# A change to a kernel

A Trainium2 kernel in raw Bass. Each change is traced through the code before it is run; then its result is given, and at the end why.

## The reference

~~~python
import numpy as np
import jax
import jax.numpy as jnp
def _softmax(x, axis=-1):
    return jax.nn.softmax(x, axis=axis)
def _gelu(x):
    return jax.nn.gelu(x, approximate=True)
def _silu(x):
    return jax.nn.silu(x)
def _sigmoid(x):
    return jax.nn.sigmoid(x)
def _layernorm(x, axis=-1, eps=1e-05):
    m = jnp.mean(x, axis=axis, keepdims=True)
    v = jnp.var(x, axis=axis, keepdims=True)
    return (x - m) / jnp.sqrt(v + eps)
def _scatter_add(tgt, idx, src, axis=0):
    return tgt.at[idx].add(src)
def _segment_sum(src, seg, n):
    return jax.ops.segment_sum(src, seg, n)
kernel_name = 'mk_xattn_ffn_d1_seqx_r4_fa3e8d'
def setup_inputs(seed: int=0):
    np.random.seed(seed)
    _w = jnp.asarray
    def _rec_inputs():
        import jax
        import jax.numpy as jnp
        _rk = jax.random.key(seed)
        x = -0.0002928 + 1 * jax.random.normal(jax.random.fold_in(_rk, 1), (8, 256, 512), jnp.float32)
        _lenS = 256 - jax.random.randint(jax.random.fold_in(_rk, 7), (8,), 0, max(1, 256 // 4) + 1, jnp.int32)
        _lenS2 = 256 - jax.random.randint(jax.random.fold_in(_rk, 8), (8,), 0, max(1, 256 // 4) + 1, jnp.int32)
        fside_S2_0 = -0.00337071 + 1.01897 * jax.random.normal(jax.random.fold_in(_rk, 11), (256,), jnp.float32)
        _ctx_2048P = jax.random.normal(jax.random.fold_in(_rk, 12), (8, 16, 512), jnp.float32)
        _ctx_2048c = jax.random.dirichlet(jax.random.fold_in(_rk, 512), 0.3 * jnp.ones((16,), jnp.float32), (8, 256))
        _ctx_2048t = jnp.einsum('bsk,bkd->bsd', _ctx_2048c, _ctx_2048P)
        _ctx_2048t = _ctx_2048t * jax.lax.rsqrt(jnp.mean(jnp.square(_ctx_2048t)) + 1e-12) * 0.953939
        ctx_2048 = 0.000675642 + 1.00031 * (_ctx_2048t + 0.3 * jax.random.normal(jax.random.fold_in(_rk, 612), (8, 256, 512), jnp.float32))
        return (x, fside_S2_0, ctx_2048)
    x, fside_S2_0, ctx_2048 = _rec_inputs()
    def _L0_xattn_setup():
        import jax, jax.numpy as jnp
        import numpy as np
        key = jax.random.key(seed)
        ks = jax.random.split(key, 5)
        B, D, L, NH = (2, 256, 512, 8)
        H = D // NH
        return {'v': jax.random.normal(ks[0], (B, D, L), jnp.float32), 'k': jax.random.normal(ks[1], (H, L), jnp.float32) * 0.1, 'bias': jax.random.normal(ks[2], (D,), jnp.float32), 'x1': jax.random.normal(ks[3], (B, D, L), jnp.float32), 'x2': jax.random.normal(ks[4], (B, D, L), jnp.float32), 'num_heads': NH}
    _L0_xattn_all = _L0_xattn_setup()
    _L0_xattn_in = {k: v for k, v in _L0_xattn_all.items() if k in ('k',)}
    del _L0_xattn_all
    def _L0_ffn_setup():
        import jax, jax.numpy as jnp
        import numpy as np
        HIDDEN = 512
        N_EXPERTS = 8
        N_SHARED = 2
        TOP_K = 2
        MOE_FF = 352
        SHARED_FF = N_SHARED * MOE_FF
        SCALE = 2.5
        BATCH, SEQ = (2, 256)
        key = jax.random.key(seed)
        ks = jax.random.split(key, 8)
        s = 0.02
        return {'hidden_states': jax.random.normal(ks[0], (BATCH, SEQ, HIDDEN), jnp.float32), 'gate_w': jax.random.normal(ks[1], (N_EXPERTS, HIDDEN), jnp.float32) * s, 'shared_wg': jax.random.normal(ks[2], (SHARED_FF, HIDDEN), jnp.float32) * s, 'shared_wu': jax.random.normal(ks[3], (SHARED_FF, HIDDEN), jnp.float32) * s, 'shared_wd': jax.random.normal(ks[4], (HIDDEN, SHARED_FF), jnp.float32) * s, 'exp_wg': jax.random.normal(ks[5], (N_EXPERTS, MOE_FF, HIDDEN), jnp.float32) * s, 'exp_wu': jax.random.normal(ks[6], (N_EXPERTS, MOE_FF, HIDDEN), jnp.float32) * s, 'exp_wd': jax.random.normal(ks[7], (N_EXPERTS, HIDDEN, MOE_FF), jnp.float32) * s}
    _L0_ffn_all = _L0_ffn_setup()
    _L0_ffn_in = {k: v for k, v in _L0_ffn_all.items() if k in ('gate_w', 'shared_wg', 'shared_wu', 'shared_wd', 'exp_wg', 'exp_wu', 'exp_wd')}
    del _L0_ffn_all
    return {'x': x, 'fside_S2_0': fside_S2_0, 'ctx_2048': ctx_2048, 'L0_xattn_k': _L0_xattn_in['k'], 'L0_ffn_gate_w': _L0_ffn_in['gate_w'], 'L0_ffn_shared_wg': _L0_ffn_in['shared_wg'], 'L0_ffn_shared_wu': _L0_ffn_in['shared_wu'], 'L0_ffn_shared_wd': _L0_ffn_in['shared_wd'], 'L0_ffn_exp_wg': _L0_ffn_in['exp_wg'], 'L0_ffn_exp_wu': _L0_ffn_in['exp_wu'], 'L0_ffn_exp_wd': _L0_ffn_in['exp_wd']}
def reference(x, fside_S2_0, ctx_2048, L0_xattn_k, L0_ffn_gate_w, L0_ffn_shared_wg, L0_ffn_shared_wu, L0_ffn_shared_wd, L0_ffn_exp_wg, L0_ffn_exp_wu, L0_ffn_exp_wd):
    import jax
    import jax.numpy as jnp
    def _L0_xattn_ref(v, k, bias, x1, x2, num_heads):
        import jax, jax.numpy as jnp
        import numpy as np
        B, D, L = v.shape
        H = D // num_heads
        fft_size = 2 * L
        vr = v.reshape(B, H, num_heads, L)
        x1r = x1.reshape(B, H, num_heads, L)
        x2r = x2.reshape(B, H, num_heads, L)
        kv = vr[:, :, :, None, :] * x2r[:, :, None, :, :]
        k_f = jnp.fft.rfft(k.astype(jnp.float32), n=fft_size)
        y = jnp.fft.irfft(jnp.fft.rfft(kv, n=fft_size) * k_f[None, :, None, None, :], n=fft_size)[..., :L]
        skip = bias.astype(jnp.float32).reshape(H, num_heads)[None, :, :, None, None]
        y = y + kv * skip
        out = jnp.einsum('bhijl,bhil->bhjl', y, x1r)
        return out.reshape(B, D, L)
    def _L0_ffn_ref(hidden_states, gate_w, shared_wg, shared_wu, shared_wd, exp_wg, exp_wu, exp_wd):
        import jax, jax.numpy as jnp
        import numpy as np
        HIDDEN = 512
        N_EXPERTS = 8
        N_SHARED = 2
        TOP_K = 2
        MOE_FF = 352
        SHARED_FF = N_SHARED * MOE_FF
        SCALE = 2.5
        BATCH, SEQ = (2, 256)
        B, S, D = hidden_states.shape
        T = B * S
        xf = hidden_states.reshape(T, D)
        scores = jax.nn.sigmoid(xf @ gate_w.T)
        topk_w, topk_idx = jax.lax.top_k(scores, TOP_K)
        topk_w = topk_w / (topk_w.sum(axis=-1, keepdims=True) + 1e-20)
        topk_w = topk_w * SCALE
        shared_out = jax.nn.silu(xf @ shared_wg.T) * (xf @ shared_wu.T) @ shared_wd.T
        h = jax.nn.silu(jnp.einsum('td,efd->etf', xf, exp_wg)) * jnp.einsum('td,efd->etf', xf, exp_wu)
        all_out = jnp.einsum('etf,edf->etd', h, exp_wd)
        picked = all_out[topk_idx, jnp.arange(T)[:, None]]
        routed_out = (topk_w[..., None] * picked).sum(axis=1)
        return (shared_out + routed_out).reshape(B, S, D)
    x = x + _L0_xattn_ref(_layernorm(x, axis=-1), L0_xattn_k, fside_S2_0, ctx_2048, ctx_2048, 8)
    x = x + _L0_ffn_ref(_layernorm(x, axis=-1), L0_ffn_gate_w, L0_ffn_shared_wg, L0_ffn_shared_wu, L0_ffn_shared_wd, L0_ffn_exp_wg, L0_ffn_exp_wu, L0_ffn_exp_wd)
    return x
_drawn_inputs = setup_inputs
def setup_inputs(seed=0):
    import zlib
    import numpy as np
    out = dict(_drawn_inputs(seed))
    spreads = {}
    factors = {'L0_ffn_gate_w': 5.244,
     'L0_ffn_shared_wg': 5.792,
     'L0_ffn_shared_wu': 5.672,
     'L0_ffn_shared_wd': 5.672,
     'L0_ffn_exp_wg': 4.618,
     'L0_ffn_exp_wu': 4.499,
     'L0_ffn_exp_wd': 4.514}
    for name, (base, spread) in spreads.items():
        noise = np.random.default_rng([zlib.crc32(name.encode()), seed]).standard_normal(out[name].shape)
        drawn = base * np.exp(spread * noise) if base else spread * noise
        out[name] = jnp.asarray(drawn.astype(out[name].dtype))
    for name, factor in factors.items():
        out[name] = (out[name] * factor).astype(out[name].dtype)
    return out
~~~

## The kernel

This version passes the check below. Parts that the changes do not touch are left out, as marked.

~~~python
from contextlib import ExitStack
import concourse.bass as bass
from concourse import mybir
ALU = mybir.AluOpType
ACT = mybir.ActivationFunctionType
AX_X = mybir.AxisListType.X
F32 = mybir.dt.float32
F16 = mybir.dt.float16
I32 = mybir.dt.int32
U32 = mybir.dt.uint32
P = 128
B, S, L = 8, 256, 512
NH = 8
H = S // NH
LB = L // P
HG = 8
G = H // HG
RG = HG * NH
TG = B * RG
Q = TG // P
T = B * S
COLS = B * NH * NH
E = 8
FF = 352
FK = -(-FF // P)
SFF = 704
SM = -(-SFF // P)
HALF = SFF % P
SH_GU = LB * 2 * SFF
SH_W = SH_GU + SM * L
SH_PIECE = 1024
SH_PIECES = -(-SH_W // SH_PIECE)
EX_W = 2 * LB * FF + FK * L
EX_PARTS = 4
EX_PIECE = EX_W // EX_PARTS
TILES = 2 * T // P + E - 1
# ... lines 37 to 42 stand in the diff
WS = 256.0
SLOTS = -(-TILES // RING) * RING
CONST_W = 4 * P + 20 + SLOTS + Q + 1
KREV = L + P
SPLITS = 3
DVE_LOWS = (0, 1, 3, 5, 7, 9, 11) + tuple(range(2 * HG - 2, H, 2))
DOWN_AT = SM
def xattn_moe(nc, x, ctx, ctx_hidden, skip, krev, gate_w, shared_w, expert_w, consts, table0, zeros, out):
    split_filters = nc.dram_tensor("split_filters", [H, 2 * KREV], F16).ap()
    filters = bass.AP(split_filters.tensor, 0, [[2 * KREV, H], [1, P], [KREV, 2], [1, L]])
    first_filter = bass.AP(krev.tensor, krev.offset, [[1, P], [1, L]])
# ... lines 54 to 61 stand in the diff
        def sem(name):
            return stack.enter_context(nc.semaphore(name))
        ps = stack.enter_context(nc.psum_tensor("banks", [P, 8, 512], F32))
        arena = sb("arena", [P, E * EX_W], F32)
        place = [0]
        def carve(words):
            place[0] += words
            return arena[:, place[0] - words:place[0]]
        kv = [carve(LB * COLS) for _ in range(2)]
        kvh = [carve(LB * COLS // 2).bitcast(F16) for _ in range(SPLITS)]
        kvl = [carve(LB * COLS // 2).bitcast(F16) for _ in range(SPLITS)]
# ... lines 73 to 75 left out
        filt_raw = carve(L).bitcast(F16)
        filt = [carve(L).bitcast(F16) for _ in range(2)]
        ctx_tok = carve(Q * L).rearrange("p (q l) -> p q l", q=Q)
        x_tok2 = carve(Q * L).rearrange("p (q l) -> p q l", q=Q)
        filt_all = prod[0:H, 0:KREV]
        filt_split = prod[0:H, KREV:2 * KREV].bitcast(F16)
        place[0] = E * EX_W - SH_W
        shared_gu = carve(SH_GU)
        shared_d = carve(SH_W - SH_GU)
        gu_h, gu_l = shared_gu[:, 0:SH_GU // 2].bitcast(F16), shared_gu[:, SH_GU // 2:SH_GU].bitcast(F16)
        d_n = SH_W - SH_GU
# ... lines 87 to 93 stand in the diff
        silu = sb("silu", [P, 512], F32)
        hm = sb("hm", [P, 512], F32)
        skipped = [hm, silu]
        hTh = sb("hTh", [P, SM, TG], F16)
        hTl = sb("hTl", [P, SM, TG], F16)
        stages = sb("stages", [P, 2 * EX_PIECE], F32)
        stage = [stages[:, 0:EX_PIECE], stages[:, EX_PIECE:2 * EX_PIECE],
                 x_tok[1].rearrange("p q l -> p (q l)")[:, 0:EX_PIECE], mixT[:, 0:EX_PIECE]]
        early = {1: 3 * EX_W, 2: 4 * EX_W, 4: 5 * EX_W}
        order = [0, 2, 1] + list(range(3, E))
        def raw_piece(e, c):
            if e in early:
                return arena[:, early[e] + c * EX_PIECE:early[e] + (c + 1) * EX_PIECE]
            return stage[c]
        def high_done(e, c):
# ... lines 109 to 117 stand in the diff
        minus_half = con[:, 4 * P + 8:4 * P + 12]
        first_row = con[:, 4 * P + 12:4 * P + 20]
# ... lines 120 to 122 left out
        tok_ids = sb("tok_ids", [P, Q], I32)
        skip_col = sb("skip_col", [P, G], F32)
        gate_raw = sb("gate_raw", [P, LB * E], F32)
        gate_h = sb("gate_h", [P, LB * E], F16)
        gate_l = sb("gate_l", [P, LB * E], F16)
# ... lines 128 to 137 left out
        picked = sb("picked", [P, Q + 1, E], F16)
        masks16 = sb("masks16", [P, 2 * P], F16)
        before16, ones16 = masks16[:, 0:P], masks16[:, P:2 * P]
        rank = sb("rank", [P, Q, E], F32)
# ... lines 142 to 148 stand in the diff
        next_row = sb("next_row", [P, E], F32)
        n_i = sb("n_i", [1, E], I32)
        n_f = sb("n_f", [1, E], F32)
        n_end = sb("n_end", [1, E], F32)
        pad_row = sb("pad_row", [P, E], I32)
        past, past_n = (mixT[0:1, EX_PIECE + i * SLOTS * E:EX_PIECE + (i + 1) * SLOTS * E]
                        .rearrange("p (t e) -> p t e", e=E) for i in range(2))
        t_start = mixT[0:1, EX_PIECE + 2 * SLOTS * E:EX_PIECE + 2 * SLOTS * E + SLOTS]
        t_exp = sb("t_exp", [1, SLOTS], F32)
        t_row = sb("t_row", [1, SLOTS], F32)
        tile_row = sb("tile_row", [1, SLOTS], I32)
        tile_w = sb("tile_w", [1, SLOTS], I32)
        tile_need = sb("tile_need", [1, SLOTS], I32)
        tile_prev = sb("tile_prev", [1, SLOTS], I32)
        turned_rows = xf.rearrange("p t a c -> p (t a c)").bitcast(F32)
        x2 = x_tok2.rearrange("p q l -> p (q l)")
        hidden = [t.rearrange("p m c -> p (m c)").bitcast(F32)[:, TG:TG + SH_PIECE] for t in (hTh, hTl)]
        shared_stage = [turned_rows[:, 0:SH_PIECE], turned_rows[:, SH_PIECE:2 * SH_PIECE],
                        x2[:, 0:SH_PIECE], x2[:, SH_PIECE:2 * SH_PIECE], stage[0][:, 0:SH_PIECE],
                        stage[1][:, 0:SH_PIECE], x2[:, 0:SH_PIECE], hidden[0], hidden[1]]
        ids = [sb(f"ids{i}", [P, 2], I32) for i in range(RING)]
        xg = [normed[:, i, :].bitcast(F16).rearrange("p (a t) -> p a t", t=P) for i in range(RING)]
        yg = [turned_rows[:, i * L:(i + 1) * L] for i in range(RING)]
        by_token, by_hidden = ([t[:, EX_PIECE + i * FK * P:EX_PIECE + (i + 1) * FK * P].bitcast(F16) for i in range(2)]
                               for t in (x_tok[1].rearrange("p q l -> p (q l)"), mixT))
        whole = (FK - 1) * P
        hm_tail = slice(FK * P - FF + whole, FK * P)
# ... lines 176 to 195 left out
        early_in = {e: [sem(f"early_in{e}{c}") for c in range(EX_PARTS)] for e in early}
        init_done = sem("init_done")
# ... lines 198 to 204 stand in the diff
        added = [sem(f"added{i}") for i in range(2)]
        kv_ready = sem("kv_ready")
# ... lines 207 to 225 left out
        xf_high = sem("xf_high")
        xf_low = sem("xf_low")
        xf_in = sem("xf_in")
# ... lines 229 to 233 left out
        pair_ready = sem("pair_ready")
# ... lines 235 to 288 left out
        def turn_bank(name, g, k):
            n = sum(len(list(turns_of(*w))) for w in turn_order[:turn_order.index((name, g))])
            return bank[6 + (n + k) % 2]
# ... lines 292 to 317 left out
        def shared_piece(i, down, gate_up):
            if i >= DOWN_AT:
                return down[:, (i - DOWN_AT) * SH_PIECE:(i - DOWN_AT + 1) * SH_PIECE]
# ... lines 321 to 328 left out
        pieces_after = [[divmod(i, EX_PARTS) for i in range(3 * EX_PARTS + sum(split_after[:m]),
                                                            3 * EX_PARTS + sum(split_after[:m + 1]))]
                        for m in range(SM)]
# ... lines 332 to 334 left out
        def _(sp):
# ... lines 336 to 342 left out
            def load_context(g):
                sp.wait_ge(skip_done, Q * g)
                load_rows(ctx_tok, ctx_rows[g], ctx_in[g])
# ... lines 346 to 351 left out
            def load_shared(i):
                if i == DOWN_AT:
                    sp.dma_start(shared_raw(i)[:, L:SH_PIECE], shared_w[:, L:SH_PIECE]).then_inc(shared_in[i], 16)
                    for copy in range(2):
                        sp.dma_start(shared_raw(i)[copy * HALF:(copy + 1) * HALF, 0:L], shared_w[0:HALF, 0:L]
                                     ).then_inc(shared_in[i], 16)
                    return
                if i >= DOWN_AT:
                    sp.dma_start(shared_raw(i), shared_w[:, (i - DOWN_AT) * SH_PIECE:(i - DOWN_AT + 1) * SH_PIECE]
                                 ).then_inc(shared_in[i], 16)
                    return
                for half in range(shared_loads(i)):
                    at = shared_w.offset + d_n + half * (SFF - HALF) + i * P
                    sp.dma_start(as_piece(shared_raw(i), i)[:, :, half, :],
                                 bass.AP(shared_w.tensor, at, [shared_w.ap[0], [2 * SFF, LB], [1, P]])
                                 ).then_inc(shared_in[i], 16)
            def load_piece(e, c):
                done = early_in[e][c] if e in early else stage_in[c]
                sp.dma_start(raw_piece(e, c), expert_w[bass.ds(e, 1), :, c * EX_PIECE:(c + 1) * EX_PIECE]
# ... lines 371 to 376 left out
            def turn_rows(g):
                if g > 0:
                    sp.wait_ge(gu_ready, SM * g)
# ... lines 380 to 386 stand in the diff
                    sp.dma_start(x_tok[0][b2 * RG:(b2 + 1) * RG, 2 * half:2 * half + 2, :],
                                 x_rows[0].rearrange("(q t) r l -> t r q l", t=2)[b2][:, 2 * half:2 * half + 2, :]
# ... lines 389 to 395 left out
            sp.dma_start(gate_raw[:], gate_w).then_inc(small_in, 16)
            load_rows(ctx_tok, ctx_rows[0], ctx_in[0])
# ... lines 398 to 405 stand in the diff
            load_shared(1)
            load_shared(2)
# ... lines 408 to 423 left out
            for g in range(1, G):
# ... lines 425 to 442 left out
                elif g == 2:
                    sp.wait_ge(base_stored, 32)
                    load_rows(x_tok[0], x_rows[3], x_in[3])
                for h in range(5, HG + 2):
                    if s0 + h < H:
# ... lines 448 to 454 stand in the diff
            load_piece(0, 2)
            sp.wait_ge(mix_done, H)
# ... lines 457 to 465 left out
            sp.wait_ge(rows_sent, 16 * 2 * Q * (G - 1))
            load_expert(4)
# ... lines 468 to 491 stand in the diff
            def turn_hidden(t, slot):
                if not isinstance(t, int) or t >= 2:
# ... lines 494 to 499 left out
                sp.dma_start(by_hidden[slot].rearrange("p (a t) -> p a t", t=P), by_token[slot], transpose=True
                             ).then_inc(hidden_in[slot], 16)
# ... lines 502 to 527 left out
            sp.wait_ge(init_done, 48)
# ... lines 529 to 531 left out
        def _(pool):
            def outer(s, tiles=None):
# ... lines 534 to 539 left out
                for lb in range(LB):
                    a = slice(lb * B, (lb + 1) * B)
                    nc.gpsimd.tensor_tensor(
                        kv[s % 2][:, lb * COLS:(lb + 1) * COLS].rearrange("p (b j i) -> p b j i", i=NH, j=NH),
                        v[:, a, None, :].to_broadcast(shape), c[:, a, :, None].to_broadcast(shape),
                        ALU.mult).then_inc(kv_ready, 1)
            def first_inverse_root(half):
                q = slice(2 * half, 2 * half + 2)
                pool.wait_ge(first_var, half + 1)
                nc.gpsimd.tensor_tensor(rstd[:, q], var_eps[:, q], minus_half[:, q], ALU.pow).then_inc(first_rstd, 1)
            def low_parts(s):
                if s not in DVE_LOWS:
                    pool.wait_ge(kvh_ready, s + Q)
                    for lb in range(LB):
                        c = slice(lb * COLS, (lb + 1) * COLS)
# ... lines 555 to 558 left out
                nc.gpsimd.tensor_tensor(rstd[:], var_eps[:], minus_half, ALU.pow).then_inc(rstd_ready, 1)
            def place(q, k):
                return bass.IndirectOffsetOnAxis(ap=row[:, q, k:k + 1], axis=0)
# ... lines 562 to 576 stand in the diff
                                        shared_piece(i, d_h, gu_h), ALU.subtract).then_inc(shared_l, 1)
            def expert_low(e, c):
                pool.wait_ge(piece_h, high_done(e, c))
                at, raw = e * (2 * EX_W) + c * EX_PIECE, raw_piece(e, c)
                for i in range(2):
                    w = slice(i * EX_PIECE // 2, (i + 1) * EX_PIECE // 2)
                    last = nc.gpsimd.tensor_tensor(experts[:, at + EX_W:at + EX_W + EX_PIECE][:, w], raw[:, w],
                                                   experts[:, at:at + EX_PIECE][:, w], ALU.subtract)
                last.then_inc(piece_l_pool, 1)
            pool.wait_ge(const_in, 16)
            first_inverse_root(0)
            first_inverse_root(1)
            pool.wait_ge(cT_in[0], 16)
            pool.wait_ge(tokT_done, Q)
# ... lines 591 to 593 left out
            for g in range(G):
                s0 = g * HG
                for h in range(HG):
# ... lines 597 to 599 left out
                        pool.wait_ge(cT_in[g + 1], 16)
                    if s0 + h + 2 < H:
# ... lines 602 to 609 stand in the diff
                        inverse_root(2 * g + 1)
                    for i in pieces_at.get((g, h), ()):
                        piece(i)
                if g == 0:
# ... lines 614 to 625 stand in the diff
                    pool.wait_ge(added[1 - slot % 2], other)
                pool.sem_inc(pool_passed, 1)
                if own is not None:
                    pool.wait_ge(added[slot % 2], own)
                pool.sem_inc(pool_passed, 1)
                pool.wait_ge(base_stored, 32 * G)
                nc.gpsimd.indirect_dma_start(
                    out=out, out_offset=bass.IndirectOffsetOnAxis(ap=ids[slot][:, 0:1], axis=0),
                    in_=yg[slot], in_offset=None, compute_op=ALU.add).then_inc(added[slot % 2], 16)
            def before_of(t):
                return pool.value_load(tile_prev[0:1, bass.ds(t, 1)], min_val=16, max_val=16 * TILES)
# ... lines 637 to 648 left out
        def _(pe):
# ... lines 650 to 680 left out
            def prepare(g, tiles=range(Q)):
                for q in tiles:
                    t = take()
                    pe.wait_ge(v_ready, Q * g + q + 1)
                    transpose_tile(t, lambda lb: normed[:, q, lb * P:(lb + 1) * P], tokT_ready)
# ... lines 686 to 693 left out
            def logits(g):
                turn[0] += Q
                t = take()
                pe.wait_ge(xf_in, 16 * Q * (g + 1))
# ... lines 698 to 713 left out
            def gate_up(g, m, banks=(GATE, UP), ahead=0):
                pe.wait_ge(hm_done, SM * g + m + 1 - ahead)
# ... lines 716 to 736 left out
            def down(g, q, first=0, end=SM):
                if q >= 2 and g < G - 1 and first == 0:
                    pe.wait_ge(base_ready, Q * g + q - 1)
                if q == 0:
                    pe.wait_ge(hm_done, SM * (g + 1) + (1 if g < G - 1 else 0))
                    pe.wait_ge(hl_ready, SM * (g + 1) - 1)
                    down_products(g, q, end=SM - 1)
                    pe.wait_ge(hl_ready, SM * (g + 1))
# ... lines 745 to 835 left out
            def tile_gate_up(t, slot, n, w):
                pe.wait_ge(rows_in[slot], 16 * n)
# ... lines 838 to 852 left out
            def tile_down(t, slot, n, w):
                if n is None:
                    pe.wait_ge(r_hl, t + 1)
                else:
                    pe.wait_ge(hidden_in[slot], 16 * n)
# ... lines 858 to 895 left out
        def _(act):
# ... lines 897 to 907 left out
            def first_filter_high():
                act.wait_ge(first_filt_in, 16)
                nc.scalar.activation(filt[0][:, 0:L].rearrange("p (t l) -> p t l", t=1),
                                     backward(filt_raw.bitcast(F32), 1), ACT.Copy, scale=WS).then_inc(first_filt_high, 1)
# ... lines 912 to 925 left out
            def layer_norm(src, done, tiles=range(Q)):
                for q in tiles:
                    nc.scalar.activation(normed[:, q, :], src[:, q, :], ACT.Identity, bias=shift[:, q:q + 1],
# ... lines 929 to 933 left out
            def turned(g, tiles=range(Q)):
                if g >= 2:
                    act.wait_ge(mix_done, HG * (g - 1))
                for q in tiles:
                    act.wait_ge(tokT_ready, Q * g + q + 1)
                    nc.scalar.copy(vT[g % 2].rearrange("p (a t) -> p a t", a=LB)[:, :, q * P:(q + 1) * P],
                                   turn_bank("prep", g, q).rearrange("p (a t) -> p a t", a=LB)
                                   ).then_inc(tokT_done, 1)
            def feed_norm(g):
# ... lines 943 to 956 stand in the diff
                                     ACT.Sigmoid, scale=1 / WS).then_inc(score_ready, 1)
            def gated(g, m, gate=GATE):
                act.wait_ge(gu_ready, SM * g + m + 1)
                p = slice(0, HALF if half_tile(m) else P)
                nc.scalar.activation(silu[p, :], gate[p, :], ACT.Silu, scale=1 / WS).then_inc(silu_ready, 1)
                act.wait_ge(hm_done, SM * g + m + 2)
                if g > 0:
                    act.wait_ge(down_ready, Q * g)
                elif m == 2:
                    act.wait_ge(shared_l, SH_PIECES)
                nc.scalar.copy(hTh[p, bass.ds(m, 1), :].rearrange("p o t -> p (o t)"), hm[p, :]).then_inc(hh_ready, 1)
            def expert(e, *parts):
                for c in parts or range(EX_PARTS):
                    high = experts[:, e * (2 * EX_W) + c * EX_PIECE:e * (2 * EX_W) + (c + 1) * EX_PIECE]
                    if e == 3 and c == 0:
                        act.wait_ge(piece_l_pool, EX_PARTS)
                    elif e == 4 and c == 0:
                        act.wait_ge(piece_l, low_count(2))
                    elif e == 5 and c == 0:
# ... lines 976 to 980 left out
                    nc.scalar.activation(high, raw_piece(e, c), ACT.Copy, scale=WS).then_inc(piece_h, 1)
            def expert_for_pool(e, c):
                act.wait_ge(early_in[e][c], 16)
                raw = raw_piece(e, c)
                at = e * (2 * EX_W) + c * EX_PIECE
                nc.scalar.activation(experts[:, at:at + EX_PIECE], raw, ACT.Copy, scale=WS)
                nc.scalar.activation(raw, raw, ACT.Copy, scale=WS).then_inc(piece_h, 1)
            def shared(i):
                act.wait_ge(shared_in[i], 16 * shared_loads(i))
                raw = shared_raw(i)
                nc.scalar.activation(shared_piece(i, d_h, gu_h), as_piece(raw, i), ACT.Copy, scale=WS)
                nc.scalar.activation(raw, raw, ACT.Copy, scale=WS).then_inc(piece_h, 1)
            act.wait_ge(filt_all_in, 16)
            nc.scalar.activation(filt_split[:, 0:KREV], filt_all, ACT.Copy, scale=WS).then_inc(filt_split_h, 1)
            nc.scalar.activation(filt_all, filt_all, ACT.Copy, scale=WS).then_inc(filt_split_h, 1)
# ... lines 996 to 1005 left out
            nc.scalar.activation(gate_h[:], gate_raw[:], ACT.Copy, scale=WS).then_inc(gate_split_h, 1)
# ... lines 1007 to 1067 left out
            def tile_silu(t):
                act.wait_ge(r_gate, t + 1)
                nc.scalar.activation(silu[:, 0:FF], bank[0][:, 0:FF], ACT.Silu, scale=1 / WS).then_inc(r_silu, 1)
            def tile_out(t, slot, n):
                act.wait_ge(ids_in[slot], 16 * n)
                act.wait_ge(r_down, t + 1)
                if n > 1 if isinstance(n, int) else True:
                    act.wait_ge(added[slot % 2], 16 * ((RING // 2) * (n - 2) + slot // 2 + 1))
                nc.scalar.activation(yg[slot], bank[4], ACT.Copy, scale=ids[slot][:, 1:2].bitcast(F32)
                                     ).then_inc(r_y, 1)
            def tile_high(t, slot, n):
                act.wait_ge(r_hm, t + 1)
                if not isinstance(n, int) or n > 0:
                    act.wait_ge(hidden_in[slot], 16 * n)
                nc.scalar.copy(by_token[slot][:, 0:FK * P], hm[:, 0:FK * P]).then_inc(r_hh, 1)
            def tile_turned_high(t, slot):
                act.wait_ge(r_hT, t - (TILES - TURNED_LAST) + 1)
                nc.scalar.copy(by_hidden[slot][:, 0:FK * P], bank[3][:, 0:FK * P]).then_inc(r_hh, 1)
# ... lines 1086 to 1108 left out
        def _(dve):
            steps = [0]
            def link(*ins):
                for i in ins:
                    i.then_inc(dve_step, 1)
                    steps[0] += 1
                dve.wait_ge(dve_step, steps[0])
# ... lines 1116 to 1125 left out
            def first_shift_by(half):
                q = slice(2 * half, 2 * half + 2)
                dve.wait_ge(first_rstd, half + 1)
                nc.vector.scalar_tensor_tensor(out=shift[:, q], in0=meanvar[:, q, 0], scalar=-1.0, in1=rstd[:, q],
                                               op0=ALU.mult, op1=ALU.mult).then_inc(first_shift, 1)
# ... lines 1131 to 1137 left out
            def first_outer(q):
# ... lines 1139 to 1145 left out
                for b in range(pairs_of):
                    a = slice(pairs_of * q + b, None, B)
                    last = nc.vector.tensor_tensor(to[:, :, b], v[:, :, b, None, :].to_broadcast(shape),
                                                   c[:, a, :, None].to_broadcast(shape), ALU.mult)
# ... lines 1150 to 1162 left out
            def products(s, h, g, blocks=range(LB)):
                if s > 0:
                    dve.wait_ge(mix_done, s)
                for n in blocks:
                    dve.wait_ge(conv_ready, LB * s + n + 1)
                    c = heads(cT[g % 2])[:, n * B:(n + 1) * B, h * NH:(h + 1) * NH]
                    nc.vector.tensor_tensor(
                        prod[:, n * COLS:(n + 1) * COLS].rearrange("p (b j i) -> p b j i", i=NH, j=NH),
                        bank[n].rearrange("p (b j i) -> p b j i", i=NH, j=NH),
                        c[:, :, None, :].to_broadcast([P, B, NH, NH]), ALU.mult).then_inc(prod_done, 1)
# ... lines 1173 to 1177 left out
            def tile_moments(src, tiles):
                link(*[nc.vector.bn_stats(stats[:, q, :], src[:, q, :]) for q in tiles])
            def moments(src, tiles=range(Q)):
                tile_moments(src, tiles)
                link(*[nc.vector.bn_aggr(meanvar[:, q, :], stats[:, q, :]) for q in range(Q)])
                nc.vector.tensor_scalar(var_eps[:], meanvar[:, :, 1], EPS, None, ALU.add).then_inc(var_ready, 1)
            def shift_by(done):
                nc.vector.scalar_tensor_tensor(out=shift[:], in0=meanvar[:, :, 0], scalar=-1.0, in1=rstd[:],
                                               op0=ALU.mult, op1=ALU.mult).then_inc(done, 1)
# ... lines 1187 to 1192 left out
            def skip_product(g, q):
                if q >= 2:
                    dve.wait_ge(skipsum_ready, Q * g + q - 1)
                if g > 0:
                    dve.wait_ge(hl_ready, SM * (g - 2) + 4 + q // 2 if g > 1 else 1 + q // 2)
                dve.wait_ge(v_ready, Q * g + q + 1)
                dve.wait_ge(ctx_in[g], 32)
                nc.vector.scalar_tensor_tensor(out=skipped[q % 2][:], in0=ctx_tok[:, q, :], scalar=skip_col[:, g:g + 1],
                                               in1=normed[:, q, :], op0=ALU.mult, op1=ALU.mult).then_inc(skip_ready, 1)
            def skip_term(g, q):
                dve.wait_ge(skipsum_ready, Q * g + q + 1)
                t, r = turn_bank("skip", g, q), x_tok[g % 3][:, q, :]
                link(nc.vector.tensor_tensor(t, t, ctx_tok[:, q, :], ALU.mult))
                nc.vector.tensor_tensor(r, t, r, ALU.add).then_inc(skip_done, 1)
            def feed_low(g, tiles=range(Q)):
# ... lines 1208 to 1214 stand in the diff
                link(*[nc.vector.max(top[:, q, :], score[:, q, :]) for q in range(Q)])
                link(*[nc.vector.max_index(topi[:, q, :], top[:, q, :], score[:, q, :]) for q in range(Q)])
                link(nc.vector.tensor_copy(topf[:], topi[:, :, 0:2]))
                shape = [P, Q, 2, E]
                for k in range(2):
# ... lines 1220 to 1222 left out
                    link(i)
                nc.vector.tensor_tensor(picked[:, 0:Q, :], onehot[:, :, 0, :], onehot[:, :, 1, :], ALU.add
                                        ).then_inc(picked_ready, 1)
# ... lines 1226 to 1232 stand in the diff
                                             next_row[:, None, :].to_broadcast([P, Q, E]), ALU.add))
                nc.vector.tensor_tensor(next_row[:], next_row[:], t[:, Q * E:(Q + 1) * E], ALU.add
                                        ).then_inc(rank_used, 1)
                for k in range(2):
                    i = nc.vector.tensor_tensor(rankhot[:, :, k, :], onehot[:, :, k, :], rank[:], ALU.mult)
                    link(i)
                link(nc.vector.tensor_reduce(rowf[:], rankhot[:], AX_X, ALU.add))
                link(nc.vector.tensor_copy(row[:], rowf[:]),
                     nc.vector.tensor_scalar(pad_row[:], next_row[:], part_no, None, ALU.add),
                     nc.vector.tensor_scalar(tok_ids[:], row_base, float(RG * g), None, ALU.add),
                     nc.vector.tensor_tensor(wsum[:], top[:, :, 0], top[:, :, 1], ALU.add))
# ... lines 1244 to 1252 stand in the diff
                link(nc.vector.tensor_scalar(n_i[:], n_f[:], float(P - 1), None, ALU.add))
                link(nc.vector.tensor_scalar(n_i[:], n_i[:], P.bit_length() - 1, None, ALU.arith_shift_right))
                link(nc.vector.tensor_copy(n_f[:], n_i[:]))
                link(nc.vector.tensor_tensor_scan(n_end[:], ones[0:1, 0:E], n_f[:], 0.0, ALU.mult, ALU.add))
                shape = [1, SLOTS, E]
                link(nc.vector.tensor_tensor(past[:], tile_no[:, :, None].to_broadcast(shape),
                                             n_end[:, None, :].to_broadcast(shape), ALU.is_ge))
                link(nc.vector.tensor_tensor(past_n[:], past[:], n_f[:, None, :].to_broadcast(shape), ALU.mult),
                     nc.vector.tensor_reduce(t_exp[:], past[:], AX_X, ALU.add))
                link(nc.vector.tensor_reduce(t_start, past_n[:], AX_X, ALU.add),
                     nc.vector.scalar_tensor_tensor(out=t_row[:], in0=t_exp[:], scalar=float(EROWS // P), in1=tile_no,
                                                    op0=ALU.mult, op1=ALU.add))
                link(nc.vector.tensor_tensor(t_row[:], t_row[:], t_start, ALU.subtract),
                     nc.vector.tensor_scalar(tile_w[:], t_exp[:], float(E - 1), float(2 * EX_W), ALU.min, ALU.mult))
                link(nc.vector.tensor_scalar(t_start, t_exp[:], float(E - 1), None, ALU.min),
                     nc.vector.tensor_scalar(tile_prev[:], tile_no, 1.0, None, ALU.add))
                follows = slice(1, SLOTS)
                link(nc.vector.tensor_scalar(tile_need[:], t_start, 1.0, float(EX_PARTS), ALU.max, ALU.mult),
                     nc.vector.tensor_tensor(t_exp[:, follows], t_exp[:, follows], t_start[:, 0:SLOTS - 1], ALU.is_equal),
                     nc.vector.tensor_scalar(tile_prev[:], tile_prev[:], 1, None, ALU.arith_shift_right))
                link(nc.vector.tensor_copy(t_start, tile_prev[:]))
                link(nc.vector.tensor_tensor(t_start[:, follows], t_start[:, follows], t_exp[:, follows], ALU.subtract))
                link(nc.vector.tensor_scalar(tile_prev[:], t_start, 16.0, None, ALU.mult))
                nc.vector.tensor_scalar(tile_row[:], t_row[:], float(E * EROWS // P), float(P), ALU.min, ALU.mult
                                        ).then_inc(tiles_ready, 1)
            def gated(g, m, up=UP):
                dve.wait_ge(silu_ready, SM * g + m + 1)
                if not isinstance(m, int) or SM * g + m > 0:
                    dve.wait_ge(hl_ready, SM * g + m)
                p = slice(0, HALF if half_tile(m) else P)
                if half_tile(m):
                    up = GATE[HALF:2 * HALF, :]
                nc.vector.scalar_tensor_tensor(out=hm[p, :], in0=up, scalar=1 / WS, in1=silu[p, :], op0=ALU.mult,
                                               op1=ALU.mult).then_inc(hm_done, 1)
                dve.wait_ge(hh_ready, SM * g + m + 1)
                one = "p o t -> p (o t)"
                low = hTh[HALF:2 * HALF, 0:1, :] if half_tile(m) else hTl[p, bass.ds(m, 1), :]
                nc.vector.tensor_tensor(low.rearrange(one), hm[p, :], hTh[p, bass.ds(m, 1), :].rearrange(one), ALU.subtract
                                        ).then_inc(hl_ready, 1)
            def add_shared(g, q):
                dve.wait_ge(down_ready, Q * g + q + 1)
                r = x_tok[g % 3][:, q, :]
                nc.vector.scalar_tensor_tensor(out=r, in0=down_bank(g, q), scalar=1 / WS, in1=r, op0=ALU.mult,
                                               op1=ALU.add).then_inc(base_ready, 1)
            def mixed(g):
                for q in range(Q):
# ... lines 1299 to 1305 left out
                    nc.vector.scalar_tensor_tensor(out=r, in0=turn_bank("out", g, q), scalar=1 / WS, in1=r,
                                                   op0=ALU.mult, op1=ALU.add).then_inc(x1_done, 1)
# ... lines 1308 to 1312 left out
            def expert_piece(e, c):
                at = e * (2 * EX_W) + c * EX_PIECE
                dve.wait_ge(piece_h, high_done(e, c))
                nc.vector.scalar_tensor_tensor(
                    out=experts[:, bass.ds(at + EX_W, EX_PIECE)], in0=raw_piece(e, c), scalar=WS,
                    in1=experts[:, bass.ds(at, EX_PIECE)], op0=ALU.mult, op1=ALU.subtract).then_inc(piece_l, 1)
# ... lines 1319 to 1349 left out
            for h in range(1, HG):
# ... lines 1351 to 1358 left out
                elif h == 3:
                    dve.wait_ge(gate_split_h, 1)
                    nc.vector.scalar_tensor_tensor(out=gate_l[:], in0=gate_raw[:], scalar=WS, in1=gate_h[:],
                                                   op0=ALU.mult, op1=ALU.subtract).then_inc(gate_split_l, 1)
# ... lines 1363 to 1440 left out
            ups = (UP, bank[1])
            for m in range(SM):
# ... lines 1443 to 1452 stand in the diff
            add_shared(G - 1, 1)
            for e, c in pieces_last[2:]:
                expert(e, c)
            def tile_gated(t):
# ... lines 1457 to 1460 left out
                nc.vector.scalar_tensor_tensor(out=hm[:, 0:whole], in0=bank[1][:, 0:whole], scalar=1 / WS,
                                               in1=silu[:, 0:whole], op0=ALU.mult, op1=ALU.mult)
                nc.vector.scalar_tensor_tensor(out=hm[:, hm_tail], in0=bank[1][:, whole:FF], scalar=1 / WS,
                                               in1=silu[:, whole:FF], op0=ALU.mult, op1=ALU.mult).then_inc(r_hm, 1)
            def tile_low(t, slot):
                dve.wait_ge(r_hm, t + 1)
                dve.wait_ge(r_hh, t + 1)
                nc.vector.tensor_tensor(by_token[slot][:, FK * P:2 * FK * P], hm[:, 0:FK * P],
                                        by_token[slot][:, 0:FK * P], ALU.subtract).then_inc(r_hl, 1)
            def tile_turned_low(t, slot):
                dve.wait_ge(r_hh, t + 1)
                nc.vector.tensor_tensor(by_hidden[slot][:, FK * P:2 * FK * P], bank[3][:, 0:FK * P],
                                        by_hidden[slot][:, 0:FK * P], ALU.subtract).then_inc(r_hl, 1)
            nc.vector.tensor_scalar(hm[:, whole:FK * P - FF + whole], iota8[:, 0:1].to_broadcast([P, FK * P - FF]),
                                    0.0, None, ALU.mult)
# ... lines 1476 to 1492 left out
def constants():
    import numpy as np
    con = np.zeros((P, CONST_W), np.float32)
# ... lines 1496 to 1503 left out
    con[:, c + 12:c + 20] = np.arange(E) * EROWS
# ... lines 1505 to 1507 left out
    table = np.zeros((TROWS, 2), np.int32)
    table[:, 0] = T + np.arange(TROWS) % P
    return con, table, np.zeros((P, L), np.float32)
def kernel(x, fside_S2_0, ctx_2048, L0_xattn_k, L0_ffn_gate_w, L0_ffn_shared_wg, L0_ffn_shared_wu, L0_ffn_shared_wd,
# ... lines 1512 to 1524 left out
    con, table, zeros = constants()
# ... lines 1526 to 1550 left out
~~~

## The check

Each version is built for the chip and then run in the instruction-level simulator with its race detector on. The run must end, and the outputs must be finite and agree with the reference within bounds. A version can fail by a data race, a semaphore race, a deadlock, NaN or inf, wrong values, a read of memory that it has not written, or a refusal by the build. The simulator fills memory that was never written with NaN and refuses most reads of bytes that still belong to an earlier tile.

## Change 1, to the kernel above

~~~diff
--- before.py
+++ after.py
@@ -37,6 +37,8 @@
 TURNED_LAST = 2
 EROWS = T + P
 TROWS = E * EROWS + P
+ROW_W = 2 * L + 16
+SLOT = slice(2 * L, 2 * L + 4)
 RING = 4
 EPS = 1e-5
 ROUTE_SCALE = 2.5
@@ -54,8 +56,8 @@
     x_rows = x.rearrange("b (g r) l -> g b r l", r=RG)
     ctx_rows = ctx.rearrange("b (g r) l -> g b r l", r=RG)
     out_rows = out[0:T, :].rearrange("(b g r) l -> g b r l", b=B, g=G)
-    pair_rows = nc.dram_tensor("pair_rows", [TROWS, 2 * L], F16).ap()
-    table = nc.dram_tensor("pair_table", [TROWS, 2], I32).ap()
+    pair_rows = nc.dram_tensor("pair_rows", [TROWS, ROW_W], F16).ap()
+    no_pair = table0[0:P, :].bitcast(F16)
     with ExitStack() as stack:
         def sb(name, shape, dt):
             return stack.enter_context(nc.sbuf_tensor(name, shape, dt))
@@ -87,7 +89,8 @@
         d_h, d_l = shared_d[:, 0:d_n // 2].bitcast(F16), shared_d[:, d_n // 2:d_n].bitcast(F16)
         experts = arena[:, :].bitcast(F16)
         x_tok = [sb(f"x_tok{i}", [P, Q, L], F32) for i in range(2)] + [x_tok2]
-        normed = sb("normed", [P, Q, L], F32)
+        normed_rows = sb("normed", [P, Q * ROW_W // 2], F32)
+        normed = normed_rows[:, 0:Q * L].rearrange("p (q l) -> p q l", q=Q)
         mixT = sb("mixT", [P, LB * TG], F32)
         xf = sb("xf", [P, 2, LB, TG], F16)
         xfh, xfl = xf[:, 0], xf[:, 1]
@@ -109,9 +112,9 @@
             return SH_PIECES + order.index(e) * EX_PARTS + c + 1
         def low_count(e):
             return EX_PARTS * (e if e > 1 else 1)
-        kept = [b.bitcast(F16).rearrange("p (q t l) -> p q t l", q=Q, t=2)
-                for b in (stages[:, 0:Q * L], stages[:, 0:Q * L], ctx_tok.rearrange("p q l -> p (q l)"),
-                          normed.rearrange("p q l -> p (q l)"))]
+        kept_in = [stages[:, 0:Q * ROW_W // 2]] * (G - 1) + [normed_rows[:, :]]
+        kept = [b.bitcast(F16).rearrange("p (q w) -> p q w", q=Q) for b in kept_in]
+        first_slot = [b.rearrange("p (q w) -> p q w", q=Q)[:, :, L:L + 2] for b in kept_in]
         con = sb("con", [P, CONST_W], F32)
         ident, block8, before, ones = (con[:, i * P:(i + 1) * P] for i in range(4))
         iota8 = con[:, 4 * P:4 * P + 8]
@@ -142,7 +145,7 @@
         rankhot = sb("rankhot", [P, Q, 2, E], F32)
         rowf = sb("rowf", [P, Q, 2], F32)
         row = sb("row", [P, Q, 2], I32)
-        pair = sb("pair", [P, Q, 2, 2], I32)
+        second_slot = sb("second_slot", [P, Q, 2], F32)
         wsum = sb("wsum", [P, Q], F32)
         winv = sb("winv", [P, Q], F32)
         wtop = sb("wtop", [P, Q, 2], F32)
@@ -198,7 +201,7 @@
         base_stored = sem("base_stored")
         rows_sent = sem("rows_sent")
         pads_sent = sem("pads_sent")
-        pairs_stored = sem("pairs_stored")
+        slots_moved = sem("slots_moved")
         ids_in = [sem(f"ids_in{i}") for i in range(RING)]
         rows_in = [sem(f"rows_in{i}") for i in range(RING)]
         hidden_in = [sem(f"hidden_in{i}") for i in range(2)]
@@ -380,7 +383,7 @@
                 for q in range(Q):
                     sp.wait_ge(xf_low, Q * g + q + 1)
                     sp.dma_start(xf[:, :, :, q * P:(q + 1) * P].rearrange("p t a c -> p (t a) c"),
-                                 kept[g][:, q].rearrange("p t l -> p (t l)"), transpose=True).then_inc(xf_in, 16)
+                                 kept[g][:, q, 0:2 * L], transpose=True).then_inc(xf_in, 16)
             sp.dma_start(filt_all, krev).then_inc(filt_all_in, 16)
             for half in range(2):
                 for b2 in range(2):
@@ -398,8 +401,8 @@
             sp.wait_ge(filt_stored, 16)
             load_filter(1)
             load_rows(x_tok[1], x_rows[1], x_in[1])
-            sp.dma_start(table, table0).then_inc(init_done, 16)
-            sp.dma_start(pair_rows[E * EROWS:TROWS, :], zeros.bitcast(F16)).then_inc(init_done, 16)
+            sp.dma_start(pair_rows[E * EROWS:TROWS, SLOT], no_pair).then_inc(init_done, 16)
+            sp.dma_start(pair_rows[E * EROWS:TROWS, 0:2 * L], zeros.bitcast(F16)).then_inc(init_done, 16)
             sp.dma_start(out[T:T + P, :], zeros).then_inc(init_done, 16)
             load_hidden(1)
             load_shared(0)
@@ -448,7 +451,7 @@
                         load_filter(s0 + h)
                     if g == 1 and h == HG - 1:
                         load_context(2)
-            sp.wait_ge(rows_sent, 16 * 2 * Q * 2)
+            sp.wait_ge(rows_sent, 16 * 2 * Q * (G - 1))
             load_piece(0, 0)
             load_piece(0, 1)
             sp.wait_ge(base_stored, 32 * 2)
@@ -468,24 +471,24 @@
             sp.wait_ge(pair_ready, G)
             for e in range(E):
                 r = sp.value_load(pad_row[0:1, e:e + 1], min_val=0, max_val=TROWS - P)
-                sp.dma_start(pair_rows[bass.ds(r, P), :], kept[G - 1][:, 0].rearrange("p t l -> p (t l)")
-                             ).then_inc(pads_sent, 16)
+                sp.dma_start(pair_rows[bass.ds(r, P), 0:2 * L], kept[G - 1][:, 0, 0:2 * L]).then_inc(pads_sent, 16)
+                sp.dma_start(pair_rows[bass.ds(r, P), SLOT], no_pair).then_inc(pads_sent, 16)
             load_expert(5)
             def row_of(t):
                 return sp.value_load(tile_row[0:1, bass.ds(t, 1)], min_val=0, max_val=TROWS - P)
             def load_tile(t, slot):
-                sp.dma_start(xg[slot], pair_rows[bass.ds(row_of(t), P), :], transpose=True).then_inc(rows_in[slot], 16)
+                sp.dma_start(xg[slot], pair_rows[bass.ds(row_of(t), P), 0:2 * L], transpose=True
+                             ).then_inc(rows_in[slot], 16)
             def load_ids(t, slot):
-                sp.dma_start(ids[slot][:], table[bass.ds(row_of(t), P), :]).then_inc(ids_in[slot], 16)
+                sp.dma_start(ids[slot][:].bitcast(F16), pair_rows[bass.ds(row_of(t), P), SLOT]).then_inc(ids_in[slot], 16)
             sp.wait_ge(tiles_ready, 1)
-            sp.wait_ge(pads_sent, 16 * E)
+            sp.wait_ge(pads_sent, 16 * 2 * E)
             sp.wait_ge(rows_sent, 16 * 2 * Q * G)
             load_tile(0, 0)
             load_tile(1, 1)
             load_expert(6)
             load_tile(2, 2)
             load_tile(3, 3)
-            sp.wait_ge(pairs_stored, 16 * 2 * Q * G)
             for t in range(RING):
                 load_ids(t, t)
             load_expert(E - 1)
@@ -562,15 +565,15 @@
             def send_rows(g):
                 pool.wait_ge(pair_ready, g + 1)
                 pool.wait_ge(xf_low, Q * (g + 1))
-                for q in range(Q):
-                    for k in range(2):
-                        nc.gpsimd.indirect_dma_start(out=pair_rows, out_offset=place(q, k), in_=kept[g][:, q].rearrange("p t l -> p (t l)"),
+                for k in range(2):
+                    if k == 1:
+                        pool.wait_ge(rows_sent, 16 * Q * (2 * g + 1))
+                        nc.gpsimd.tensor_copy(first_slot[g].bitcast(I32), second_slot[:].bitcast(I32)
+                                              ).then_inc(slots_moved, 1)
+                        pool.wait_ge(slots_moved, g + 1)
+                    for q in range(Q):
+                        nc.gpsimd.indirect_dma_start(out=pair_rows, out_offset=place(q, k), in_=kept[g][:, q],
                                                      in_offset=None).then_inc(rows_sent, 16)
-            def send_pairs():
-                for q in range(Q):
-                    for k in range(2):
-                        nc.gpsimd.indirect_dma_start(out=table, out_offset=place(q, k), in_=pair[:, q, k, :],
-                                                     in_offset=None).then_inc(pairs_stored, 16)
             def piece(i):
                 pool.wait_ge(piece_h, i + 1)
                 nc.gpsimd.tensor_tensor(shared_piece(i, d_l, gu_l), as_piece(shared_raw(i), i),
@@ -602,8 +605,6 @@
                         outer(s0 + h + 2)
                     if g == 0 and h == 2:
                         inverse_root(1)
-                    elif h == 0 and g >= 2:
-                        send_pairs()
                     elif g > 0 and h == 1:
                         inverse_root(2 * g)
                     elif 0 < g < G - 1 and h == 4:
@@ -614,12 +615,10 @@
                     pool.wait_ge(init_done, 48)
                 else:
                     send_rows(g - 1)
-            send_pairs()
             inverse_root(2 * G - 1)
             for c in range(EX_PARTS):
                 expert_low(1, c)
             send_rows(G - 1)
-            send_pairs()
             def add_tile(t, slot, own, other):
                 pool.wait_ge(r_y, t + 1)
                 if other is not None:
@@ -943,14 +942,14 @@
                 act.wait_ge(shift_ready, g + 1)
                 if g == 0:
                     act.wait_ge(shared_l, 6)
-                elif g == 1:
-                    act.wait_ge(rows_sent, 16 * 2 * Q)
+                elif g < G - 1:
+                    act.wait_ge(rows_sent, 16 * 2 * Q * g)
                 for q in range(Q):
                     if q >= 2:
                         act.wait_ge(xf_low, Q * g + q - 1)
                     x, by = x_tok[g % 3][:, q, :], dict(bias=shift[:, q:q + 1], scale=rstd[:, q:q + 1])
                     nc.scalar.activation(turn_bank("feed", g, q), x, ACT.Identity, **by).then_inc(xf_ready, 1)
-                    nc.scalar.activation(kept[g][:, q, 0, :], x, ACT.Identity, **by).then_inc(xf_high, 1)
+                    nc.scalar.activation(kept[g][:, q, 0:L], x, ACT.Identity, **by).then_inc(xf_high, 1)
             def scores(g):
                 act.wait_ge(logit_ready, g + 1)
                 nc.scalar.activation(score[:], turn_bank("xf", g, 0)[:, 0:Q * E].rearrange("p (q e) -> p q e", e=E),
@@ -1208,7 +1207,7 @@
                 for q in tiles:
                     dve.wait_ge(xf_ready, Q * g + q + 1)
                     dve.wait_ge(xf_high, Q * g + q + 1)
-                    nc.vector.tensor_tensor(kept[g][:, q, 1, :], turn_bank("feed", g, q), kept[g][:, q, 0, :],
+                    nc.vector.tensor_tensor(kept[g][:, q, L:2 * L], turn_bank("feed", g, q), kept[g][:, q, 0:L],
                                             ALU.subtract).then_inc(xf_low, 1)
             def pick(g):
                 dve.wait_ge(score_ready, g + 1)
@@ -1226,7 +1225,6 @@
             def pairs(g):
                 t = turn_bank("rank", g, 0)
                 if g > 0:
-                    dve.wait_ge(pairs_stored, 16 * 2 * Q * g)
                     dve.wait_ge(rows_sent, 16 * 2 * Q * g)
                 dve.wait_ge(rank_ready, g + 1)
                 link(nc.vector.tensor_tensor(rank[:], t[:, 0:Q * E].rearrange("p (q e) -> p q e", e=E),
@@ -1244,9 +1242,10 @@
                 link(nc.vector.tensor_scalar(wsum[:], wsum[:], 1e-20, None, ALU.add))
                 link(nc.vector.reciprocal(winv[:], wsum[:]))
                 link(nc.vector.tensor_tensor(wtop[:], top[:, :, 0:2], winv[:, :, None].to_broadcast([P, Q, 2]), ALU.mult))
-                link(nc.vector.tensor_scalar(pair[:, :, :, 1].bitcast(F32), wtop[:], ROUTE_SCALE / WS, None, ALU.mult),
-                     nc.vector.tensor_copy(pair[:, :, 0, 0], tok_ids[:]))
-                nc.vector.tensor_copy(pair[:, :, 1, 0], tok_ids[:]).then_inc(pair_ready, 1)
+                slots = (first_slot[g], second_slot[:])
+                link(*[nc.vector.tensor_scalar(slots[k][:, :, 1], wtop[:, :, k], ROUTE_SCALE / WS, None, ALU.mult)
+                       for k in range(2)], nc.vector.tensor_copy(slots[0][:, :, 0].bitcast(I32), tok_ids[:]))
+                nc.vector.tensor_copy(slots[1][:, :, 0].bitcast(I32), tok_ids[:]).then_inc(pair_ready, 1)
             def tile_table():
                 dve.wait_ge(rank_used, G)
                 link(nc.vector.tensor_tensor(n_f[:], next_row[0:1, :], first_row[0:1, :], ALU.subtract))
@@ -1443,10 +1442,10 @@
                 gated(G - 1, m, ups[m % 2])
                 if m == 0:
                     pairs(G - 1)
+                if m == SM - 1:
+                    tile_table()
                 for e, c in pieces_after[m]:
                     expert(e, c)
-                if m == 3:
-                    tile_table()
             for e, c in pieces_last[0:2]:
                 expert(e, c)
             add_shared(G - 1, 0)
~~~

### Trace

1. Hunks in order.
   - `ROW_W = 2*L+16` = 1040 and `SLOT` = 1024:1028 are added.
   - `pair_rows` widens to 1040 F16. DRAM `table` goes, and `no_pair` is table0's first 128 rows as F16.
   - `normed` becomes the first 2048 words of `normed_rows`, which has 4·520 = 2080 words.
   - `kept[0..2]` all lie in `stages[:, 0:2080]`, and `kept[3]` in `normed_rows`. `first_slot` is words 512:514 of each 520-word row.
   - `pair` becomes `second_slot`. `pairs_stored` becomes `slots_moved`.
   - Transpose source, init DMAs, pad DMAs, `load_tile` and `load_ids` change their slices.
   - The wait before `load_piece(0, 0)` rises from 256 to 384.
   - `send_rows` goes k-major with a Pool copy between, and `send_pairs` goes.
   - `feed_norm` waits for g = 1 and 2. `feed_low` and `pairs` use the new layout.
   - `tile_table` moves to m = 5, before that trip's expert pieces.

2. Shapes. RG = 64, TG = 512, Q = 4, G = 4. EX_W = 4352, EX_PIECE = 1088, so `stages` has 2176 words and 2080 fit. High parts take F16 0:512, low parts 512:1024, slot 1024:1028. The transpose reads 0:1024, so writing the slot during it touches other bytes.

3. Is the transpose source still aligned? A row is 2080 bytes = 65·32, so every q starts on 32 bytes, which the Trainium skill's transpose constraints ask for. The dtype is 2-byte, the partition count 128, and the stream remains SP. Legal.

4. Does the Pool copy race the k = 0 sends? For g = 0 Pool issues four DMAs and waits `rows_sent` 64; for g = 1 it waits 192 = 128+64; for g = 3, 448. Nothing later is issued before each wait, so only full completion can meet it. `slots_moved` reaches g+1 before the k = 1 sends. The copy is SBUF to SBUF, I32 to I32. If the engine rounds through fp32, token ids below 2^24 stay exact and a weight's bits near 2^30 move by about 64 units, near 1e-5 relative. Harmless.

5. Can DVE overwrite `second_slot` too early? `pairs(g)` keeps `dve.wait_ge(rows_sent, 16 * 2 * Q * g)`; the k = 1 sends of g-1 follow the Pool copy, so both the copy and the sends are over. In `pairs`, `link` waits for the weights and first ids; the last copy carries `pair_ready`.

6. Is `kept[2]` safe in `stages`? `feed_norm(2)` now waits 256, both sends of groups 0 and 1. The transposes of group 1 precede `pair_ready` 2 through `xf_in`, logits, scores and ranks. For deadlock: 256 comes from `send_rows(1)` at the end of Pool's g = 2 loop, while `inverse_root(6)` for this feed comes at g = 3, h = 1, later anyway. No cycle here.

7. Shared pieces 4 and 5 use stage words 0:1024 and 1088:2112. `feed_norm(0)` waits `shared_l` 6, so their raw readers are done. SP's `load_piece(0, 0)` waits 384, hence `kept[2]` is sent. `send_rows(2)` ends Pool's g = 3 loop. Whether ACT asks for expert 0 before that lies in omitted lines 1007-1067; nothing is charged for it.

8. `kept[3]` shifts by 8 words per q over `normed`, crossing into the next q's old data. `shift_ready` 4 follows `x1_done` of the last group, whose skip and token readers finished. The `xg` loads wait `rows_sent` 512 and `pads_sent` 256 = 16·2·8. These close.

9. Pads and ids. `no_pair` gives ids T..T+127 and weight 0 for 128 rows after each expert's last; the tail gets the same at init. A tile reads at most 127 rows past the end. `load_ids` moves 4 F16 into 2 I32, 8 bytes each side. Removing the full-table initialisation leaves no read row without a slot.

10. Are all bytes of each sent row written? The send is `in_=kept[g][:, q]`, 1040 F16 = 520 words. Writers: words 0:256 (high), 256:512 (low), 512:514 (slot). Words 514:520 have no writer in this layout, so any older contents must cover them.

11. In `stages`: q = 0 reads 514:520, inside shared piece 4's 0:1024. q = 2 and q = 3 read 1554:1560 and 2074:2080, inside piece 5's 1088:2112. q = 1 reads 1034:1040, which neither piece covers; the first printed 1088-word load of stage[0] waits for 384, after three groups. An omitted write could exist.

12. In `normed_rows`: q = 0, 1, 2 read 514:520, 1034:1040, 1554:1560, old `normed` data. For q = 3 the row is 1560:2080, with high and low to 2072, slot 2072:2074, and 2074:2080 left. `normed` ends at 2048 and `xg` is carved from it. The name `normed_rows` is new, and the diff shows each use of it: no memset or load reaches 2074:2080. So `send_rows(3)`, q = 3, reads 24 bytes per partition never written.

13. Does anything consume them? `load_tile` takes 0:1024 and `load_ids` takes 1024:1028, so the values never reach the output. The DMA's source read remains. If the simulator judges only consumed values, the version survives; the Trainium skill does not say.

14. `tile_table` at m = 5 still follows `pairs(3)`. SP needs `tiles_ready` before `load_expert(6)`; whether `pieces_after[4]` reaches expert 6 depends on an omitted list. Space: normed gains 128 bytes, `pair` to `second_slot` saves 32; the total cannot be formed.

15. Weighing. Synchronisation closes throughout the printed lines. The certain irregularity is the send of row padding without a writer: q = 1 of `stages` probably at group 0, and q = 3 of `normed_rows` at group 3 on every schedule. The forecast is a refusal of that read, with real doubt because the bytes are dead.

Verdict before the run: it reads memory that it has not written, or goes out of bounds (chance of passing: 42 in 100).

### Result

The version produced NaN or inf.

~~~text
NonfiniteError: stages has 28 nan elements, 0.021033653846153848%
~~~

## Trying a fix

The message names `stages`. 28 elements at 0.0210337% give 133120 = 128·1040, one `kept[g][:, q]` row block read as F16 by a `rows_sent` send. Most likely q = 0 is sent with finite fp32 words 514:520 left by a shared piece: six low halves, plus the weight's at word 513, each a NaN pattern about once in 32, some 28 of 7·128. The row viewed as F16 by `kept` sets it off; `load_ids` repeats it for the slot, typed F16 by `pair_rows`. Separately, words 1034:1040 of `stages` have no printed writer before the sends, and 2074:2080 of `normed_rows` have none. A repair can move rows and slots as 4-byte words, and must also write every pad. F32 suits: paired finite F16 values never form an fp32 NaN, and the check stays active.

~~~diff
--- before.py
+++ after.py
@@ -39,5 +39,5 @@
 TROWS = E * EROWS + P
 ROW_W = 2 * L + 16
-SLOT = slice(2 * L, 2 * L + 4)
+SLOT = slice(L, L + 2)
 RING = 4
 EPS = 1e-5
@@ -57,6 +57,7 @@
     ctx_rows = ctx.rearrange("b (g r) l -> g b r l", r=RG)
     out_rows = out[0:T, :].rearrange("(b g r) l -> g b r l", b=B, g=G)
-    pair_rows = nc.dram_tensor("pair_rows", [TROWS, ROW_W], F16).ap()
-    no_pair = table0[0:P, :].bitcast(F16)
+    pair_rows = nc.dram_tensor("pair_rows", [TROWS, ROW_W // 2], F32).ap()
+    pair_halves = pair_rows.bitcast(F16)
+    no_pair = table0[0:P, :].bitcast(F32)
     with ExitStack() as stack:
         def sb(name, shape, dt):
@@ -115,5 +116,7 @@
         kept_in = [stages[:, 0:Q * ROW_W // 2]] * (G - 1) + [normed_rows[:, :]]
         kept = [b.bitcast(F16).rearrange("p (q w) -> p q w", q=Q) for b in kept_in]
-        first_slot = [b.rearrange("p (q w) -> p q w", q=Q)[:, :, L:L + 2] for b in kept_in]
+        kept_words = [b.rearrange("p (q w) -> p q w", q=Q) for b in kept_in]
+        first_slot = [b[:, :, L:L + 2] for b in kept_words]
+        row_pad = [b[:, :, L + 2:ROW_W // 2] for b in kept_words]
         con = sb("con", [P, CONST_W], F32)
         ident, block8, before, ones = (con[:, i * P:(i + 1) * P] for i in range(4))
@@ -403,5 +406,5 @@
             load_rows(x_tok[1], x_rows[1], x_in[1])
             sp.dma_start(pair_rows[E * EROWS:TROWS, SLOT], no_pair).then_inc(init_done, 16)
-            sp.dma_start(pair_rows[E * EROWS:TROWS, 0:2 * L], zeros.bitcast(F16)).then_inc(init_done, 16)
+            sp.dma_start(pair_rows[E * EROWS:TROWS, 0:L], zeros).then_inc(init_done, 16)
             sp.dma_start(out[T:T + P, :], zeros).then_inc(init_done, 16)
             load_hidden(1)
@@ -472,5 +475,5 @@
             for e in range(E):
                 r = sp.value_load(pad_row[0:1, e:e + 1], min_val=0, max_val=TROWS - P)
-                sp.dma_start(pair_rows[bass.ds(r, P), 0:2 * L], kept[G - 1][:, 0, 0:2 * L]).then_inc(pads_sent, 16)
+                sp.dma_start(pair_rows[bass.ds(r, P), 0:L], kept_words[G - 1][:, 0, 0:L]).then_inc(pads_sent, 16)
                 sp.dma_start(pair_rows[bass.ds(r, P), SLOT], no_pair).then_inc(pads_sent, 16)
             load_expert(5)
@@ -478,8 +481,8 @@
                 return sp.value_load(tile_row[0:1, bass.ds(t, 1)], min_val=0, max_val=TROWS - P)
             def load_tile(t, slot):
-                sp.dma_start(xg[slot], pair_rows[bass.ds(row_of(t), P), 0:2 * L], transpose=True
+                sp.dma_start(xg[slot], pair_halves[bass.ds(row_of(t), P), 0:2 * L], transpose=True
                              ).then_inc(rows_in[slot], 16)
             def load_ids(t, slot):
-                sp.dma_start(ids[slot][:].bitcast(F16), pair_rows[bass.ds(row_of(t), P), SLOT]).then_inc(ids_in[slot], 16)
+                sp.dma_start(ids[slot][:].bitcast(F32), pair_rows[bass.ds(row_of(t), P), SLOT]).then_inc(ids_in[slot], 16)
             sp.wait_ge(tiles_ready, 1)
             sp.wait_ge(pads_sent, 16 * 2 * E)
@@ -573,5 +576,5 @@
                         pool.wait_ge(slots_moved, g + 1)
                     for q in range(Q):
-                        nc.gpsimd.indirect_dma_start(out=pair_rows, out_offset=place(q, k), in_=kept[g][:, q],
+                        nc.gpsimd.indirect_dma_start(out=pair_rows, out_offset=place(q, k), in_=kept_words[g][:, q],
                                                      in_offset=None).then_inc(rows_sent, 16)
             def piece(i):
@@ -1245,5 +1248,7 @@
                 slots = (first_slot[g], second_slot[:])
                 link(*[nc.vector.tensor_scalar(slots[k][:, :, 1], wtop[:, :, k], ROUTE_SCALE / WS, None, ALU.mult)
-                       for k in range(2)], nc.vector.tensor_copy(slots[0][:, :, 0].bitcast(I32), tok_ids[:]))
+                       for k in range(2)], nc.vector.tensor_copy(slots[0][:, :, 0].bitcast(I32), tok_ids[:]),
+                     nc.vector.tensor_scalar(row_pad[g], wtop[:, :, 0:1].to_broadcast([P, Q, ROW_W // 2 - L - 2]), 0.0, None,
+                                             ALU.mult))
                 nc.vector.tensor_copy(slots[1][:, :, 0].bitcast(I32), tok_ids[:]).then_inc(pair_ready, 1)
             def tile_table():
~~~

All 520 words of each sent row now have a writer ordered before `pair_ready`, and every transfer that carries a weight is F32; only the finite 0:1024 halves are read as F16. No semaphore total changes, since `link` counts its own members, and no SBUF is added. The new risks are the F16 view of a DRAM tensor under a dynamic transposed load, and a fault behind this one in the left-out lines, such as a space or ordering fault. Passing seems likelier than not. Chance of passing: 73 in 100.

The patched version passed the check.

The run confirms that moving rows and slots as F32, with the pads written, satisfies the check; it was not run on a chip. The retyping only quiets the check, since the same bytes move. The `row_pad` write ends a read of padding without a printed writer, but was not tested alone, and "must ... write every pad" is too strong: a send of only 514 words would read no pad, though that was not run. "No semaphore total changes" is wrong for `dve_step`: each `pairs` raises it by one more, and `link` counts that increment. That q = 0 held a shared piece's leftovers is likely only. The patch takes back nothing that the change set out to do.

## Why change 1 failed

The rule, a non-finite check in the dtype of the view, is read off the message's element count. Before the change, `pair` and `table` carried ids and weights as I32, and an F16 row held only its high and low parts, so these sends read no weight and no leftover fp32 word as F16. On a chip the F16 send has equal dtypes on both sides, so it casts nothing, and the Trainium skill gives the default DMA op as memcpy: only the checker objects.

The trace in hindsight. The forecast named a refused read of never-written bytes; the run reported NaN, so its outcome and main cause were wrong, though it found the padding words. Step 10 decided it: "any older contents must cover them" is not enough, since old fp32 contents that are finite can be NaN when read as F16, and so can the weight in the written slot. Step 15, "a refusal of that read", fails too: q = 0 is sent before q = 1, and its padding is likely covered. Step 4's "move by about 64 units" should be at most 32, half the spacing below 2^30. Step 13's doubt is partly settled: bytes that nobody consumes are still checked. Steps 11 and 12 found a second gap, which the patched version fills with `row_pad`; no run shows what it would have reported alone. Steps 7, 11 and 14 leaned on left-out lines.

To carry over. When a change packs fp32 or int32 words and leftover padding into a row moved as F16, check which dtype each DMA view gives those bytes, as well as whether they were written, because this checker tests finiteness in the view's dtype.
